# A change to a kernel

A Trainium2 kernel in Tile. Each change is traced through the code before it is run; then its result is given, and at the end why.

## The inputs

From the reference program:

~~~python
kernel_name = 'mk_prb_d2_jaxref_r8_3d2618'
~~~

The reference program's inputs, by name, type and shape:

~~~text
L0_attn_x: float32 [16, 512, 128]
L0_attn_wq_w: float32 [128, 128]
L0_attn_wk_w: float32 [128, 128]
L0_attn_wv_w: float32 [128, 128]
L0_attn_q_norm_w: float32 [128]
L0_attn_k_norm_w: float32 [128]
L0_attn_alpha_w: float32 [1, 8192]
L0_attn_theta_w: float32 [1, 8192]
L0_attn_eta_w: float32 [1, 8192]
L0_attn_mem_w0: float32 [256, 128]
L0_attn_mem_w1: float32 [128, 256]
L0_attn_mem_ln_w: float32 [128]
L0_ffn_conv_w: float32 [128, 128, 3]
L0_ffn_conv_b: float32 [128]
L0_ffn_wqkv: float32 [384, 128]
L0_ffn_bqkv: float32 [384]
L0_ffn_wo: float32 [128, 128]
L0_ffn_bo: float32 [128]
L0_ffn_ln1_g: float32 [128]
L0_ffn_ln1_b: float32 [128]
L0_ffn_gate_w: float32 [128, 8]
L0_ffn_gate_b: float32 [8]
L0_ffn_w1: float32 [8, 128, 512]
L0_ffn_b1: float32 [8, 512]
L0_ffn_w2: float32 [8, 512, 128]
L0_ffn_b2: float32 [8, 128]
L0_ffn_ln2_g: float32 [128]
L0_ffn_ln2_b: float32 [128]
L1_attn_Wqkv_w: float32 [384, 128]
L1_attn_Wqkv_b: float32 [384]
L1_attn_conv_w: float32 [128, 128, 3]
L1_attn_conv_b: float32 [128]
L1_attn_out_w: float32 [128, 128]
L1_attn_out_b: float32 [128]
L1_ffn_gate_weight: float32 [32, 128]
L1_ffn_gate_up_proj: float32 [32, 192, 128]
L1_ffn_down_proj: float32 [32, 128, 96]
~~~

## The kernel

This version passes the check below. Parts that the changes do not touch are left out, as marked.

~~~python
from contextlib import ExitStack
import numpy as np
import concourse.bass as bass
import concourse.tile as tile
from concourse import mybir
from concourse._compat import with_exitstack
F32 = mybir.dt.float32
I32 = mybir.dt.int32
FR = mybir.dt.float32r
BF = mybir.dt.bfloat16
AF = mybir.ActivationFunctionType
ALU = mybir.AluOpType
AX = mybir.AxisListType
P = 128
B, S, D = 16, 512, 128
N = B * S
TB = S // P
CHUNK = 64
NC = S // CHUNK
INTER = 256
HEADS, DH = 16, 8
NG = 4
# ... lines 23 to 26 left out
NTILE = N // P
BASE_LR = 0.01
TURN = 2750
ARRAY = 860
SCALE = 1.0 / float(np.sqrt(DH))
BIG = 3.0e38
XW = D + EXP1
ROWSA = ["qn", "kn", "mln"]
ROWS0 = ["g1", "b1n", "bv0", "bo0"]
ROWSB = ["g2", "b2n", "bv1", "bo1"]
COLS = {"cb0": 0, "bq0": 1, "bk0": 2, "bq1": 3, "bk1": 4, "cb1": 5, "iota": 6, "fb": 7}
NCOLS = 7 + EXP0 * 4
CONST = {"ident": 128, "ones": 128}
CONST0 = {"selp": 128, "mjc": 64, "mc": 8, "w3": 192}
CONST1 = {"tri": 128, "caus": 512, "iotr": 128}
PA = {"wq": 128, "wk": 128, "wv": 128, "mem": 512, "w1T": 256}
PB = {"cw": 384, "wq": 128, "wk": 128, "wv": 128, "wo": 128}
PD = {"wq": 128, "wk": 128, "wv": 128, "cw": 384, "wo": 128, "gw": 32}
def offsets(table):
    out, at = {}, 0
    for name, width in table.items():
        out[name] = (at, at + width)
        at += width
    return out, at
class Pack:
    def __init__(self, t, table):
        self.t, (self.at, _) = t, offsets(table)
    def __call__(self, name):
        lo, hi = self.at[name]
        return self.t[:, lo:hi]
def bc(ap, axis, n):
    u = ap.unsqueeze(axis)
    shape = list(u.shape)
    shape[axis] = n
    return u.to_broadcast(shape)
@with_exitstack
def network(ctx: ExitStack, tc: tile.TileContext, a, out):
    nc = tc.nc
    PSUM = bass.MemoryType.PSUM
    const = ctx.enter_context(tc.tile_pool(name="const", bufs=1))
    dram = ctx.enter_context(tc.tile_pool(name="dram", bufs=1, space=bass.MemoryType.DRAM))
    sm = ctx.enter_context(tc.tile_pool(name="sm", bufs=4))
    acc = dram.tile([N + P, D], F32, name="acc")
    ao = dram.tile([B, P, TB, D], F32, name="ao")
    x1d = dram.tile([2, B, P, S], F32, name="x1d")
    xw = dram.tile([N, XW], F32, name="xw")
    xt = dram.tile([2, B, P, S], F32, name="xt")
    ctab = dram.tile([EXP1 * NTILE, P], F32, name="ctab")
    zrow = dram.tile([2, NH, S], F32, name="zrow")
    rowd = {
        n: [dram.tile([NT8, 2, 32, S], F32, name=f"{n}{i}") for i in range(3)]
        for n in ("rq0", "rk0", "rq1", "rk1", "r2")
    }
    topd = [dram.tile([TB * 16, P], F32, name=f"top{i}") for i in range(4)]
    acc_b = acc[0:N, :].rearrange("(b t p) d -> b p t d", t=TB, p=P)
# ... lines 82 to 85 left out
    def load(pool, name, shape):
        t = pool.tile(shape, F32, bufs=1, name="sb_" + name)
        nc.sync.dma_start(t, a[name])
        return t
    def load_rows(pool, name, names):
        t = pool.tile([P, len(names) * D], F32, bufs=1, name="sb_" + name)
        nc.sync.dma_start(t, a[name].partition_broadcast(P))
        return {n: t[:, i * D : (i + 1) * D] for i, n in enumerate(names)}
    C = Pack(load(const, "const", [P, sum(CONST.values())]), CONST)
# ... lines 95 to 98 left out
    gates0 = [const.tile([P, P], F32, name=f"pr{i}") for i in range(2)]
    for t in gates0:
        nc.gpsimd.memset(t, 0.0)
    nhalf = const.tile([P, 8], F32, name="nhalf")
    nc.gpsimd.memset(nhalf, -0.5)
    phalf = const.tile([P, 1], F32, name="phalf")
    nc.gpsimd.memset(phalf, 0.5)
    totT = const.tile([EXP1, NTILE], F32, name="totT")
    row = load_rows(const, "rowsC", ["gb"])
    def col(name, i=0):
        k = COLS[name] + i
        return cols[:, k : k + 1]
    pools, done, locks, clock, newest, cleared, held, read, cell = {}, {}, set(), [0], [None], [None], [0], [0], []
    lent = set()
    def mark(*m):
        done[m] = clock[0]
    def after(*marks, lag=0):
        while not all(m in done and clock[0] >= done[m] + lag for m in marks):
            yield
    def acquire(name):
        while name in locks:
            yield
        locks.add(name)
    def take(free, got):
        while not free:
            yield
        got.append(free.pop(0))
    def room():
        while held[0] >= pools["work"]:
            yield
    def hold(name):
        held[0] += 1
        return work(name)
    def drop():
        read[0] += 1
    def work(name):
        return pools["ps"].tile([P, 512], F32, tag="work", bufs=pools["work"], name=name)
    def toks(ap):
        return ap.rearrange("p (t d) -> p t d", d=P)
    def flat(ap):
        return ap.rearrange("p t d -> p (t d)")
    load_ns, look_ns, array_ns, at_ffn = [0.0], [0.0], [0.0], [-9]
    def mm(o, lhsT, rhs, start=True, stop=True):
        n = int(np.prod(rhs.shape[1:]))
        if lhsT.dtype == FR:
            load_ns[0] += 0.5 * (0.45 * n + 105)
        else:
            t = 0.42 * n if lhsT.shape[-1] == 32 and n >= P else 2 * max(0.834 * n, 110)
            load_ns[0] += t
            array_ns[0] += t
        nc.tensor.matmul(o, lhsT=lhsT, rhs=rhs, start=start, stop=stop)
    def fill():
        n = int((ARRAY - array_ns[0]) / 1.67) // P * P
        if clock[0] - at_ffn[0] > 2 and n > 0 and held[0] < pools["work"]:
            o = work("fill")
            nc.tensor.matmul(o[:, 0:n], lhsT=ident, rhs=cell[0][:, 0:n], start=True, stop=True)
        array_ns[0] = 0.0
    def rsqrt(dst, src, scale, eps, n):
        t = sm.tile([P, n], F32, tag="rs_t", name="rs_t")
        nc.gpsimd.tensor_scalar(t, src, scale, eps, ALU.mult, ALU.add)
        nc.gpsimd.tensor_tensor(dst, t, nhalf[:, :n], ALU.pow)
    def moments(src, out):
        st = sm.tile([P, TB, 6], F32, tag="ln_st", name="ln_st")
        mv = sm.tile([P, TB, 2], F32, tag="ln_mv", name="ln_mv")
        rs = sm.tile([P, TB], F32, tag="ln_rs", name="ln_rs")
        for t in range(TB):
            nc.vector.bn_stats(st[:, t, :], src[:, t, :])
            nc.vector.bn_aggr(mv[:, t, :], st[:, t, :])
            if t == 1:
                yield
        rsqrt(rs, mv[:, :, 1], 1.0, 1e-5, TB)
        out.append((mv, rs))
        yield
    def layernorm(dst, src, gain=None, shift=None, on=None):
# ... lines 173 to 175 left out
        for t in range(TB):
            (on or (nc.gpsimd,))[t % len(on or (0,))].tensor_scalar(
                dst[:, t, :], src[:, t, :], mv[:, t, 0:1], rs[:, t : t + 1], ALU.subtract, ALU.mult
            )
            if t % 2 == 1:
                yield
        if gain is not None:
            nc.gpsimd.tensor_tensor(dst, dst, bc(gain, 1, TB), ALU.mult)
            yield
            nc.gpsimd.tensor_tensor(dst, dst, bc(shift, 1, TB), ALU.add)
            yield
    def turn4(src, name="tp"):
        tp = work(name)
        for t in range(4):
            nc.tensor.transpose(tp[:, t * P : (t + 1) * P], src(t), ident)
        load_ns[0] += 600
        array_ns[0] += 600
        return tp
    def transpose_tokens(dst, src):
        nc.scalar.copy(dst, turn4(lambda t: src[:, t, :]))
    def rms_rows(dst, y, n, pool):
        ss = sm.tile([P, n], F32, tag="ss", name="ss")
        for t in range(n):
            sq = pool.tile([P, D], F32, tag="junk", name="sq")
            nc.scalar.activation(sq, y[:, t, :], AF.Square, accum_out=ss[:, t : t + 1])
        rsqrt(dst, ss, 1.0 / D, 1e-6, n)
    def ends(stage, name):
        yield from stage
        mark(*name)
    def idle(n):
        for _ in range(n):
            yield
    class Turns:
        def __init__(self, stages):
            self.stages, self.live, self.turn = stages, [], 0
        def run(self, until=None):
            while (self.stages or self.live) and (until is None or not until()):
                self.live += [x[1:] for x in self.stages if x[0] <= self.turn]
                self.stages = [x for x in self.stages if x[0] > self.turn]
                self.live.sort(key=lambda x: x[0])
                newest[0] = cleared[0] = None
                step = lambda x: next(x[1], StopIteration) is not StopIteration
                left = [x for x in self.live if x[0] == 0 and step(x)]
                with ExitStack() as behind:
                    if newest[0] is not None:
                        behind.enter_context(tc.issue_after(newest[0].ins))
                    left += [x for x in self.live if x[0] == 1 and step(x)]
                    if cleared[0] is not None:
                        behind.enter_context(tc.issue_after(cleared[0].ins))
                    left += [x for x in self.live if x[0] > 1 and step(x)]
# ... lines 226 to 233 left out
    def padded_values(pool, i):
        vp = pool.tile([P, TB, HEADS, 32], F32, bufs=1, name=f"vp{i}")
        return ready_values(vp)
    def ready_values(vp):
        nc.gpsimd.memset(vp, 0.0)
        for j in range(2):
            nc.gpsimd.memset(
                vp.rearrange("p t (b j) x -> p (t b) j x", j=2)[:, :, j, 16 * j + DH : 16 * j + DH + 1], 1.0
            )
        free_values.append(vp)
        yield
    def split_rows(p, bias, order, dst):
        yield from acquire("split")
        hi = att.tile([P, S], FR, tag="hi", bufs=1, name="hi")
        lo = att.tile([P, S], FR, tag="lo", bufs=1, name="lo")
        nc.scalar.activation(hi, p, AF.Identity, bias=bias)
        yield
        nc.vector.scalar_tensor_tensor(lo, p, bias, hi.bitcast(F32), ALU.add, ALU.subtract)
        drop()
        at = dst.rearrange("t r (d j) s -> j (t r d) s", j=4)
# ... lines 254 to 257 left out
    def project_values(w, bias, src, vp):
# ... lines 259 to 266 left out
        for j in range(2):
            nc.vector.tensor_tensor(
                v[:, :, :, j, 16 * j : 16 * j + DH], src[:, :, :, j, :], bc(b8[:, :, j, :], 1, TB), ALU.add
            )
        drop()
        yield
    def widths(causal):
        for i in range(TB):
            n = S if not causal else S - i * P
            per = {S: 1, 3 * P: 1, 2 * P: 2, P: 4}[n]
            for t in range(0, NH, per):
                yield i, n, per, t
    def rows_in(slot, c, src_q, src_k):
        q, kx, _ = slot
        for r in range(2):
            for dst, src in ((q, src_q), (kx, src_k)):
                nc.sync.dma_start(
                    dst[64 * r : 64 * r + 32, :, :].bitcast(F32),
                    src[NH * c : NH * c + NH, r].rearrange("t x s -> x t s"),
                )
            nc.sync.dma_start(q[64 * r + 32 : 64 * r + 34, :, :].bitcast(F32), zrow)
    def largest(slot, causal):
        q, k, at = slot
        yield from acquire("p1")
        nm = att.tile([P, TB, 2, NH], F32, tag="nm", bufs=2, name="nm")
        for i, n, per, t in widths(causal):
            qt = TB - 1 - i
            look_ns[0] = {S: 2050, 3 * P: 1800, 2 * P: 2450, P: 3000}[n] if causal else 1750
            s = pools["ps"].tile([P, 2, 512], F32, tag="p1", bufs=pools["p1"], name="s1")
            sv = s[:, :, 0 : per * n].rearrange("p r (i n) -> p r i n", i=per)
            for u in range(per):
                for r in range(2):
                    rr = slice(64 * r, 64 * r + 64)
                    mm(sv[:, r, u, :], q[rr, t + u, qt * P : (qt + 1) * P], k[rr, t + u, :n])
            if causal and per == 1:
                for r in range(2):
                    newest[0] = nc.vector.tensor_tensor_reduce(
                        out=sv[:, r, 0, :], in0=sv[:, r, 0, :], in1=row["caus"][:, S - n :], scale=1.0, scalar=-BIG,
                        op0=ALU.add, op1=ALU.max, accum_out=nm[:, qt, r, t : t + 1],
                    )
            else:
                if causal:
                    dg = sv[:, :, :, n - P : n]
                    nc.vector.tensor_tensor(dg, dg, bc(bc(row["caus"][:, S - P :], 1, per), 1, 2), ALU.add)
                newest[0] = nc.vector.tensor_reduce(nm[:, qt, :, t : t + per], sv, AX.X, ALU.max)
            yield
# ... lines 313 to 317 left out
        nc.vector.scalar_tensor_tensor(
            mp[:, :, :, 1, :].bitcast(FR), nm, -1.0, mp[:, :, :, 0, :], ALU.mult, ALU.subtract
        )
        yield
# ... lines 322 to 324 left out
        m = att.tile([TB * 16, P], FR, tag="m", bufs=1, name="m")
        nc.scalar.copy(m, tp[0 : TB * 16, 0:P])
        nc.sync.dma_start(at, m.bitcast(F32))
        at = at.rearrange("(a r i t) s -> r i t a s", r=2, i=2, t=NH)
# ... lines 329 to 332 left out
    def weighted(slot, vp, c, causal, cn, name):
# ... lines 334 to 338 left out
        def values(heads):
# ... lines 340 to 348 left out
            if kt == TB - 1 and t == NH - 1:
                cs = att.tile([P, S], F32, tag="cs", bufs=1, name="cs")
# ... lines 351 to 353 left out
        def tail(least):
            if not got and "ctx" not in locks:
                locks.add("ctx")
                got.append(pools["ps"].tile([P, 512], F32, tag="ctx", bufs=1, name="pc"))
            if got and len(old) >= least:
                locks.add("values")
                for _ in range(min(len(old) // 4, 2)):
                    values([old.pop(0) for _ in range(4)])
        for i, (kt, n, per, t) in enumerate(widths(causal)):
            while len(old) >= pools["heads"] and not got and "ctx" in locks:
                yield
            s = pools["ps"].tile([P, 2, 512], F32, tag="p2", bufs=pools["p2"], name="s2")
            sv = s[:, :, 0 : per * n].rearrange("p r (i n) -> p r i n", i=per)
            for u in range(per):
                for r in range(2):
                    rr = slice(64 * r, 64 * r + 64)
                    mm(sv[:, r, u, :], k[rr, t + u, kt * P : (kt + 1) * P], q[rr, t + u, S - n :])
            tail(pools["heads"])
            pool = pools["weights"][i % len(pools["weights"])]
            e = pool.tile([P, 2, 512], F32, tag="e", bufs=3, name="e")
# ... lines 374 to 381 left out
            for u in range(per):
                for r in range(2):
                    old.append((kt, n, t + u, r, ev[:, r, u, :]))
                    if pool is not att:
                        lent.add(id(old[-1]))
            yield
# ... lines 388 to 390 left out
    def summed(old, tail, last, c, cnv):
# ... lines 392 to 400 left out
        rec = sm.tile([P, TB * NG, 2], F32, tag="rec", name="rec")
        nc.vector.reciprocal(rec, tv[:, :, :, DH])
        nc.vector.tensor_tensor(cnv[:, :, c], tv[:, :, :, 0:DH], bc(rec, 3, DH), ALU.mult)
        drop()
        yield
    def conv(o, w, src):
        mm(o, w(1), src, stop=False)
        mm(o[:, 1:S], w(0), src[:, 0 : S - 1], start=False, stop=False)
        mm(o[:, 0 : S - 1], w(2), src[:, 1:S], start=False)
    credit, fetched = [0.0], {}
    def fetch1(w1, w2, e):
        w1[e] = ff.tile([P, DFF], F32, tag="ew1", bufs=2, name="ew1")
        nc.sync.dma_start(w1[e], a["ew1"][:, e, :])
    def fetch2(w1, w2, e):
        w2[e] = ff.tile([P, 4, D], F32, tag="ew2", bufs=2, name="ew2")
        nc.sync.dma_start(w2[e], a["ew2"][:, e])
    def fetch0(b):
        x1T = ff.tile([P, S], F32, tag="x1T", bufs=1, name="x1T")
        nc.sync.dma_start(x1T, x1d[1, b])
        fetched[b] = x1T, {}, {}
        fetch1(*fetched[b][1:], 0)
        fetch2(*fetched[b][1:], 0)
    def ffn(b):
        yield from after(("x1", b))
        ac = ff.tile([P, TB, D], F32, tag="x1", bufs=1, name="ac")
        nc.sync.dma_start(flat(ac), x1d[0, b])
        if b not in fetched:
            fetch0(b)
            yield from idle(3)
        x1T, w1, w2 = fetched.pop(b)
        padded = gates0[b % 2]
        pr = padded[:, 0 : TB * EXP0].rearrange("p (t e) -> p t e", e=EXP0)
        prT = ff.tile([P, P], F32, tag="y", bufs=2, name="prT")
        def gate():
# ... lines 435 to 439 left out
            mx = sm.tile([P, TB], F32, tag="mx", name="mx")
            nc.vector.tensor_tensor(pr, pgt, bc(row["gb"][:, 0:EXP0], 1, TB), ALU.add)
            drop()
            nc.vector.tensor_reduce(mx, pr, AX.X, ALU.max)
            nc.vector.tensor_tensor(pr, pr, bc(mx, 2, EXP0), ALU.subtract)
            yield
            nc.scalar.activation(pr, pr, AF.Exp)
            yield
            sp = sm.tile([P, TB], F32, tag="sp", name="sp")
            nc.vector.tensor_reduce(sp, pr, AX.X, ALU.add)
            nc.vector.reciprocal(sp, sp)
            nc.vector.tensor_tensor(pr, pr, bc(sp, 2, EXP0), ALU.mult)
            yield
            yield from room()
            ptp = work("ptp")
            nc.tensor.transpose(ptp[:, 0:P], padded, ident)
            nc.scalar.copy(prT, ptp[:, 0:P])
            yield from idle(2)
            yield from room()
            pb2 = work("pb2")
            mm(pb2, prT, eb2)
            y = ff.tile([P, TB, D], F32, tag="y", bufs=2, name="y")
# ... lines 462 to 465 left out
        def first(i):
            e, f = divmod(i, 4)
            if e + 1 < EXP0 and f < 2:
                (fetch1, fetch2)[f](w1, w2, e + 1)
            ph = work("phe")
            mm(ph, w1[e][:, f * P : (f + 1) * P], x1T)
            hs[i] = ff.tile([P, S], F32, tag="hTe", bufs=3, name="hTe")
            nc.scalar.activation(hs[i], ph, AF.Relu, bias=col("fb", i))
            if i == n - 1 and ("x1", b + 1) in done:
                fetch0(b + 1)
        def second(i):
# ... lines 477 to 485 left out
            if f == 3:
                y = ff.tile([P, TB, D], F32, tag="y", bufs=2, name="y")
# ... lines 488 to 495 left out
        gating, at = gate(), 0
        while at < len(units):
# ... lines 498 to 500 left out
            if pools["pairs"]:
                more = more // 2 * 2 if "values" not in locks or more > 3 else 0
            if credit[0] > -2000:
                more = max(more, int((look_ns[0] - load_ns[0] - 400) / 1000 + 0.7))
# ... lines 505 to 516 left out
    ORDERED = {mybir.EngineType.PE}
    NT = B // 2
    main = ExitStack()
    att = main.enter_context(tc.tile_pool(name="att", bufs=1))
    fa = main.enter_context(tc.tile_pool(name="fa", bufs=2))
    ff = main.enter_context(tc.tile_pool(name="ff", bufs=1))
    ps = main.enter_context(tc.tile_pool(name="psum", bufs=1, space=PSUM))
    pools.update(ps=ps, p1=1, p2=1, work=3, weights=[att], heads=4, pairs=True)
    Wt = Pack(load(fa, "pb", [P, sum(PB.values())]), PB)
    cell.append(Wt.t)
    row.update(load_rows(fa, "rows0", ROWS0))
    free_slots, free_values = [], []
    def score_slot(pool, i, on):
        q = pool.tile([P, NH, S], FR, bufs=1, name=f"qx{i}")
        k = pool.tile([P, NH, S], FR, bufs=1, name=f"kx{i}")
        return ready_slot((q, k, topd[i]), on)
    def ready_slot(slot, on):
        for t, value in zip(slot, (0.0, 1.0)):
            on.memset(t.bitcast(F32), value)
            yield
        free_slots.append(slot)
    fresh = [score_slot(att, i, (nc.gpsimd, nc.vector, nc.gpsimd)[i]) for i in range(3)]
    fresh += [padded_values(att, i) for i in range(2)]
    maxima = [att.tile([P, P], F32, bufs=1, name=f"mp{i}") for i in range(2)]
    for t in maxima:
        nc.gpsimd.memset(t, 0.0)
    th = const.tile([P, NT, NC], F32, name="th")
    gates = const.tile([P, 2, NC], F32, name="gates")
    beta = const.tile([P, NC], F32, name="beta")
    eta = gates[:, 1, :]
    main.enter_context(tc.manual_schedule(engines=ORDERED))
    def logistic(ap):
        nc.vector.tensor_scalar(ap, ap, 0.5, 0.5, ALU.mult, ALU.add)
    def norm0(p0):
        zero = p0.tile([P, D], F32, bufs=1, name="zero")
# ... lines 552 to 555 left out
        xnT = p0.tile([P, N], F32, bufs=1, name="xnT")
        live["xnT"] = xnT
        def one(b):
            xb = p0.tile([P, TB, D], F32, tag="xb", bufs=8, name="xb")
            with ExitStack() as first:
                if b < 4:
                    first.enter_context(tc.high_priority())
                nc.sync.dma_start(xb, x_b[b])
            yield from layernorm(xb, xb, on=(nc.vector,) if b < 4 else (nc.vector, nc.gpsimd))
            yield from room()
            transpose_tokens(xnT[:, b * S : (b + 1) * S], xb)
            nc.sync.dma_start(xt[0, b], xnT[:, b * S : (b + 1) * S])
            mark("xn", b)
            yield
        yield from side(*[one(b) for b in range(B)])
        x_bct = xnT.rearrange("p (bc t) -> p bc t", t=CHUNK)
        w3 = C0("w3").rearrange("p (t g) -> p t g", g=3)
        yield from room()
# ... lines 574 to 578 left out
        gT = p0.tile([3, P], F32, bufs=1, name="gT")
# ... lines 580 to 585 left out
        g3 = p0.tile([P, 3], F32, bufs=1, name="g3")
        nc.vector.tensor_copy(g3, pgt)
        gr = p0.tile([P, 80], F32, bufs=1, name="gr")
# ... lines 589 to 605 left out
    def silu_half(dst, lhs, w):
        yield from room()
        p = hold("pj")
        for t in range(4):
            mm(p[:, t * D : (t + 1) * D], lhs(t), w)
        nc.scalar.activation(dst, p, AF.Tanh)
        yield
        nc.vector.scalar_tensor_tensor(dst, dst, 1.0, p, ALU.add, ALU.mult)
        drop()
        yield
    def side(*parts):
        going, parts = [], list(parts)
        while parts or going:
            if parts:
                going.append(parts.pop(0))
            going = [g for g in going if next(g, StopIteration) is not StopIteration]
            yield
    def timed(*parts):
        parts, at = list(parts), 0
        while parts:
            parts = [(t, g) for t, g in parts if t > at or next(g, StopIteration) is not StopIteration]
            at += 1
            yield
    def scan(s1):
        A = Pack(load(s1, "pa", [P, sum(PA.values())]), PA)
        row.update(load_rows(s1, "rowsA", ROWSA))
        for n in ("wq", "wk", "wv"):
            nc.scalar.mul(A(n), A(n), 0.5)
        mem = A("mem")
        w1, w0T = mem[:, 0:INTER], mem[:, INTER:]
        w1T = A("w1T").rearrange("p (i o) -> p i o", o=D)
        ln = row["mln"]
        surp = s1.tile([P, 2 * INTER], F32, name="surp")
        nc.gpsimd.memset(surp, 0.0)
        sln = s1.tile([P, D], F32, name="sln")
        nc.gpsimd.memset(sln, 0.0)
        def tokens_of(c):
            xc = s1.tile([P, B, CHUNK], F32, tag="gy", name="xc")
            nc.sync.dma_start(xc, xt[0].rearrange("b p (c t) -> c p b t", t=CHUNK)[c])
            return xc.rearrange("p b t -> p (b t)")
        ks = {}
        def project(c):
            xc = tokens_of(c)
            yield from idle(3)
            k = s1.tile([P, NT, D], F32, tag="k", bufs=2, name="k")
            v = s1.tile([P, NT, D], F32, tag="v", bufs=2, name="v")
            def half(dst, w, q):
                return silu_half(
                    flat(dst[:, 4 * q : 4 * q + 4, :]),
                    lambda t: xc[:, (4 * q + t) * P : (4 * q + t + 1) * P], A(w),
                )
            yield from side(half(k, "wk", 0), half(k, "wk", 1), half(v, "wv", 0), half(v, "wv", 1))
            ks[c] = k, v
            mark("read", c)
            rk = sm.tile([P, NT], F32, tag="r_k", name="r_k")
            rms_rows(rk, k, NT, s1)
            yield
            nc.gpsimd.tensor_tensor(k, k, bc(row["kn"], 1, NT), ALU.mult)
            yield
            nc.gpsimd.tensor_tensor(k, k, bc(rk, 2, D), ALU.mult)
            yield
            nc.gpsimd.tensor_tensor(v, k, v, ALU.subtract)
            yield from idle(2)
            mark("keys", c)
        def step(c):
            yield from after(("keys", c))
            k, kv = ks.pop(c)
            eb = s1.tile([P, 2 * INTER + D], F32, tag="eb", name="eb")
            def before():
                yield from idle(4)
                for s_, m_, lo, hi in ((surp, mem, 0, 2 * INTER), (sln, ln, 2 * INTER, 2 * INTER + D)):
                    nc.gpsimd.tensor_scalar(s_, s_, eta[:, c : c + 1], None, ALU.mult)
                    yield
                    nc.gpsimd.tensor_scalar(eb[:, lo:hi], m_, beta[:, c : c + 1], None, ALU.mult)
                    yield
                    nc.gpsimd.tensor_tensor(eb[:, lo:hi], eb[:, lo:hi], s_, ALU.add)
                    yield
            kT = s1.tile([P, NT * P], F32, tag="kT", name="kT")
            h = s1.tile([P, NT, INTER], F32, tag="h", name="h")
            ds = s1.tile([P, NT, INTER], F32, tag="ds", name="ds")
            hT = [s1.tile([P, 2, S], F32, tag=f"hT{q}", name=f"hT{q}") for q in range(2)]
            ry = sm.tile([P, NT], F32, tag="r_y", name="r_y")
            tr = sm.tile([P, NT], F32, tag="tr", name="tr")
            m = sm.tile([P, NT], F32, tag="m", name="m")
            yh = s1.tile([P, NT, D], F32, tag="yh", name="yh")
            g, late = [None, None], {}
            def turned(dst, src, q):
                yield from room()
                nc.scalar.copy(dst[:, q * S : (q + 1) * S], turn4(src))
                yield
            def hidden(q):
                yield from room()
                pp = hold("pp").rearrange("p (t i) -> p t i", i=INTER)
                for t in range(2):
                    mm(pp[:, t, :], kT[:, (2 * q + t) * P : (2 * q + t + 1) * P], w0T)
                hq, dq = h[:, 2 * q : 2 * q + 2, :], ds[:, 2 * q : 2 * q + 2, :]
                sg = s1.tile([P, 2, INTER], F32, tag="sg", bufs=2, name="sg")
                nc.scalar.activation(sg, pp, AF.Tanh, scale=0.5)
                nc.scalar.activation(sg, sg, AF.Copy, scale=0.5, bias=0.5)
                yield
                nc.vector.tensor_tensor(hq, sg, pp, ALU.mult)
                drop()
                nc.gpsimd.tensor_tensor(dq, hq, sg, ALU.mult)
                nc.gpsimd.tensor_tensor(dq, sg, dq, ALU.subtract)
                nc.gpsimd.tensor_tensor(dq, dq, hq, ALU.add)
                yield
            def hidden_turned(q, i):
                yield from room()
                tp = turn4(lambda t: h[:, 4 * q + t, i * P : (i + 1) * P])
                nc.scalar.copy(hT[q][:, i, :], tp)
                yield
            def gradient(q):
                a4 = slice(4 * q, 4 * q + 4)
                yield from room()
                py = toks(work("py"))
                for t in range(4):
                    for i in range(2):
                        mm(
                            py[:, t, :], hT[q][:, i, t * P : (t + 1) * P], w1T[:, i, :], start=(i == 0), stop=(i == 1)
                        )
                yq = yh[:, a4, :]
                nc.scalar.copy(yq, py)
                rms_rows(ry[:, a4], yq, 4, s1)
                gt = s1.tile([P, 2, 4, D], F32, tag=f"hT{q}", name="gt")
                gq, tq = gt[:, 0], gt[:, 1]
                g[q] = gq
                yield from idle(3)
                nc.vector.tensor_tensor(yq, yq, bc(ry[:, a4], 2, D), ALU.mult)
                nc.gpsimd.tensor_tensor(tr[:, a4], ry[:, a4], th[:, a4, c], ALU.mult)
                yield
                nc.vector.tensor_tensor(gq, yq, bc(ln, 1, 4), ALU.mult)
                yield
                nc.vector.tensor_tensor(gq, gq, kv[:, a4, :], ALU.add)
                yield from after(("read", c + 1) if c + 1 < NC else ("read", c))
                if q == 0:
                    late["gy"] = s1.tile([P, NT, D], F32, tag="gy", name="gy")
                gy = late["gy"][:, a4, :]
                yield
                nc.vector.tensor_tensor(gy, gq, yq, ALU.mult)
                yield
                nc.vector.tensor_tensor(tq, gy, bc(ln, 1, 4), ALU.mult)
                yield
                nc.gpsimd.tensor_tensor(gy, gy, bc(th[:, a4, c], 2, D), ALU.mult)
                nc.vector.tensor_reduce(m[:, a4], tq, AX.X, ALU.add)
                nc.vector.tensor_scalar(m[:, a4], m[:, a4], -1.0 / D, None, ALU.mult)
                yield
                nc.vector.tensor_tensor(gq, gq, bc(ln, 1, 4), ALU.mult)
                yield
                nc.vector.tensor_tensor(tq, yq, bc(m[:, a4], 2, D), ALU.mult)
                nc.vector.tensor_tensor(gq, gq, tq, ALU.add)
                yield
# ... lines 757 to 760 left out
            def back(q):
                yield from room()
                pp = hold("pdh").rearrange("p (t i) -> p t i", i=INTER)
                for t in range(2):
                    mm(pp[:, t, :], dyT[:, (2 * q + t) * P : (2 * q + t + 1) * P], w1)
                dq = ds[:, 2 * q : 2 * q + 2, :]
                yield
                nc.vector.tensor_tensor(dq, dq, pp, ALU.mult)
                drop()
                yield
# ... lines 771 to 776 left out
            dyT = s1.tile([P, NT * P], F32, tag="kT", name="dyT")
# ... lines 778 to 783 left out
            for q in range(4):
                for t in range(4):
                    u = 4 * (q % 2) + t
                    lo, l, r = ((0, g[q % 2][:, t, :], h), (INTER, k[:, u, :], ds))[q // 2]
                    mm(pgr[:, lo : lo + INTER], l, r[:, u, :], start=(u == 0), stop=(u == NT - 1))
                yield
            yield from room()
            pln = work("pln")[:, 0:D]
            for t in range(NT):
                mm(pln, ones, gy[:, t, :], start=(t == 0), stop=(t == NT - 1))
            if c + 2 < NC:
                turns.stages.append((turns.turn, 3, project(c + 2)))
            n2 = sm.tile([P, 2], F32, tag="n2", name="n2")
            junk = s1.tile([P, 2 * INTER], F32, tag="sg", bufs=2, name="junk")
            nc.scalar.activation(junk, pgr, AF.Square, accum_out=n2[:, 0:1])
            nc.scalar.activation(junk[:, 0:D], pln, AF.Square, accum_out=n2[:, 1:2])
            gsb = s1.tile([P, 2 * INTER + D], F32, tag="kT", name="gsb")
# ... lines 801 to 804 left out
            n1 = sm.tile([P, 1], F32, tag="n1", name="n1")
# ... lines 806 to 810 left out
            cl = sm.tile([P, 1], F32, tag="cl", name="cl")
            nc.scalar.copy(cl, pn)
            nc.gpsimd.tensor_tensor(cl, cl, phalf, ALU.pow)
            nc.gpsimd.tensor_scalar(cl, cl, 1e-6, None, ALU.add)
            yield from idle(2)
            nc.vector.reciprocal(cl, cl)
            nc.vector.tensor_scalar(cl, cl, 1.0, -1.0, ALU.min, ALU.mult)
            whole, tail = slice(0, 2 * INTER), slice(2 * INTER, 2 * INTER + D)
            nc.vector.scalar_tensor_tensor(mem, gsb[:, whole], cl, eb[:, whole], ALU.mult, ALU.add)
            nc.vector.scalar_tensor_tensor(ln, gsb[:, tail], cl, eb[:, tail], ALU.mult, ALU.add)
            yield
            yield from room()
            nc.vector.scalar_tensor_tensor(surp, gsb[:, whole], cl, surp, ALU.mult, ALU.add)
            nc.vector.scalar_tensor_tensor(sln, gsb[:, tail], cl, sln, ALU.mult, ALU.add)
            pw = work("pw")[:, 0:INTER]
# ... lines 826 to 831 left out
        for c in range(NC):
            yield from step(c)
        def readout(b):
            xb = s1.tile([P, TB, D], F32, tag=("k", "v")[b % 2], bufs=2, name="xb")
            nc.sync.dma_start(xb, x_b[b])
            xT = s1.tile([P, S], F32, tag=("hT0", "kT")[b % 2], name="xTr")
            nc.sync.dma_start(xT, xt[0, b])
            yield from idle(2)
            q = s1.tile([P, TB, D], F32, tag=("yh", "eb", "gy")[b % 3], name="rq")
            yield from silu_half(flat(q), lambda t: xT[:, t * P : (t + 1) * P], A("wq"))
            rq = sm.tile([P, TB], F32, tag="r_q", name="r_q")
            rms_rows(rq, q, TB, s1)
            nc.gpsimd.tensor_tensor(q, q, bc(row["qn"], 1, TB), ALU.mult)
            nc.gpsimd.tensor_tensor(q, q, bc(rq, 2, D), ALU.mult)
            yield from idle(5)
            yield from room()
            qT = s1.tile([P, S], F32, tag="sg", bufs=2, name="qT")
            transpose_tokens(qT, q)
            yield from idle(1)
            hT = s1.tile([P, 2, S], F32, tag=("h", "ds")[b % 2], name="hTq")
            def hidden(i):
                yield from room()
                pp = hold("ppq")
                mm(pp, w0T[:, i * P : (i + 1) * P], qT)
                nc.scalar.activation(hT[:, i, :], pp, AF.Tanh, scale=0.5)
                nc.scalar.activation(hT[:, i, :], hT[:, i, :], AF.Copy, scale=0.5, bias=0.5)
                yield
                nc.vector.tensor_tensor(hT[:, i, :], hT[:, i, :], pp, ALU.mult)
                drop()
                yield
            yield from side(hidden(0), hidden(1))
            yield from room()
            py = toks(work("pyq"))
            for t in range(TB):
                for i in range(2):
                    mm(py[:, t, :], hT[:, i, t * P : (t + 1) * P], w1T[:, i, :], start=(i == 0), stop=(i == 1))
            ry = sm.tile([P, TB], F32, tag="r_yq", name="r_yq")
            y = s1.tile([P, TB, D], F32, tag=("h", "ds")[b % 2], name="yq")
            nc.scalar.copy(y, py)
            rms_rows(ry, y, TB, s1)
            yield from idle(3)
            nc.vector.tensor_tensor(y, y, bc(ry, 2, D), ALU.mult)
            nc.gpsimd.tensor_tensor(y, y, bc(ln, 1, TB), ALU.mult)
            nc.gpsimd.tensor_tensor(y, y, q, ALU.add)
            nc.gpsimd.tensor_tensor(y, y, xb, ALU.add)
            yield from idle(3)
            nc.sync.dma_start(acc_b[b], y)
            yield
        live, b = [], 0
        while live or b < B:
            if b < B:
                live.append(readout(b))
                b += 1
            for _ in range(6):
                live = [g for g in live if next(g, StopIteration) is not StopIteration]
                yield
    live = {}
    def front0(b):
        z = live[0, b] = {}
        yield from after(("xn", b))
        if b == 0:
            xT = live["xnT"][:, 0:S]
        else:
            xT = fa.tile([P, S], F32, tag="st", bufs=2, name="xT")
            nc.sync.dma_start(xT, xt[0, b])
            yield from idle(2)
        yield from room()
        pcv = work("pcv")
        conv(pcv, lambda j: Wt("cw")[:, j * P : (j + 1) * P], xT)
        xcT = z["xcT"] = fa.tile([P, S], F32, tag="xcT", bufs=3, name="xcT")
# ... lines 902 to 912 left out
        z["vp"], = got
        yield from project_values(Wt("wv"), row["bv0"], xcT, z["vp"])
        mark("vals", 0, b)
    def tops(layer, b, i, c):
        yield from after(("rows", layer, b, i))
        got, z = [], live[layer, b]
        yield from take(free_slots, got)
        z[i, c] = got[0]
        rows_in(got[0], c, z["r2"] if i else z["rq"], z["rk"])
        yield from idle(3)
        yield from largest(got[0], layer == 1)
        mark("tops", layer, b, i, c)
    def back(layer, b, i, c):
        yield from after(("tops", layer, b, i, c), lag=5)
        yield from after(("vals", layer, b))
        z = live[layer, b]
        if c == 0:
            z["cn"] = (l1 if layer else fa).tile([P, TB, D], F32, tag="cn", bufs=2, name="cn")
        yield from weighted(z[i, c], z["vp"], c, layer == 1, z["cn"], ("back", layer, b, i, c))
    def post0(b):
# ... lines 933 to 937 left out
        cT = fa.tile([P, S], F32, tag="st", bufs=2, name="cT")
        transpose_tokens(cT, cn)
        yield from idle(2)
        yield from room()
        po = toks(hold("po"))
        for t in range(TB):
            tk = slice(t * P, (t + 1) * P)
            mm(po[:, t, :], cT[:, tk], Wt("wo"), stop=False)
            mm(po[:, t, :], xcT[:, tk], ident, start=False)
        x1 = fa.tile([P, TB, D], F32, tag="x1", bufs=1, name="x1")
        yield
        nc.vector.tensor_tensor(x1, po, bc(row["bo0"], 1, TB), ALU.add)
        drop()
        yield
        yield from layernorm(x1, x1, row["g1"], row["b1n"])
        yield from idle(4)
        nc.sync.dma_start(x1d[0, b], flat(x1))
        yield from room()
        x1T = fa.tile([P, S], F32, tag="st", bufs=2, name="x1T")
# ... lines 957 to 960 left out
    def experts0():
        for b in range(B):
            yield from ffn(b)
    TA = 32
# ... lines 965 to 971 left out
    with tc.tile_pool(name="p0", bufs=1) as p0:
        turns.stages += [(t, 2, stage) for t, stage in zip((0, 8, 22, 2, 24), fresh)]
        stage = norm0(p0)
        turns.stages.append((0, 3, ends(stage, ("norm0",))))
        turns.run(until=lambda: ("norm0",) in done)
    with tc.tile_pool(name="scan", bufs=1) as s1:
        turns.stages.append((turns.turn, 3, ends(scan(s1), ("scan",))))
        turns.run(until=lambda: ("scan",) in done)
    l1 = main.enter_context(tc.tile_pool(name="l1", bufs=2))
    mw = main.enter_context(tc.tile_pool(name="mow", bufs=1))
    D1 = Pack(load(l1, "pd", [P, sum(PD.values())]), PD)
    C1 = Pack(load(l1, "const1", [P, sum(CONST1.values())]), CONST1)
    row.update(load_rows(l1, "rowsB", ROWSB), caus=C1("caus"), tri=C1("tri"))
    for _ in score_slot(l1, 3, nc.gpsimd):
        pass
    for _ in padded_values(l1, 2):
        pass
    pools["pairs"] = True
    def middle(mid, b):
        yield from after(("ffn", b))
        ac = mid.tile([P, TB, D], F32, tag="am", bufs=2, name="am")
        nc.sync.dma_start(flat(ac), x1d[0, b])
        xa = mid.tile([P, TB, D], F32, tag="st", bufs=4, name="xa")
        nc.sync.dma_start(xa, acc_b[b])
        x2 = mid.tile([P, TB, D], F32, tag="st", bufs=4, name="x2")
        yield from idle(2)
        yield from layernorm(x2, ac, row["g2"], row["b2n"])
        nc.gpsimd.tensor_tensor(x2, x2, xa, ALU.add)
        yield from idle(3)
        nc.sync.dma_start(acc_b[b], x2)
        xwt = mid.tile([P, TB, XW], F32, tag="xwt", bufs=1, name="xwt")
        xn2 = xwt[:, :, 0:D]
        yield from layernorm(xn2, x2)
        yield from idle(3)
        yield from room()
        xT = mid.tile([P, S], F32, tag="st", bufs=4, name="xT2")
        transpose_tokens(xT, xn2)
        nc.sync.dma_start(xt[1, b], xT)
        mark("x2", b)
        yield from idle(2)
        yield from room()
        prl = work("prl")[:, 0 : TB * EXP1].rearrange("p (t e) -> p t e", e=EXP1)
        for t in range(TB):
            mm(prl[:, t, :], xT[:, t * P : (t + 1) * P], D1("gw"))
        lg = sm.tile([P, TB, EXP1], F32, tag="lg", name="lg")
        nc.scalar.copy(lg, prl)
        yield
        t8 = sm.tile([P, TB, TOPK], F32, tag="t8", name="t8")
        lr = sm.tile([P, TB, EXP1], F32, tag="lr", name="lr")
# ... lines 1021 to 1026 left out
        nc.vector.tensor_tensor(lr, lr, lg, ALU.not_equal)
        nc.vector.tensor_tensor(lg, lg, bc(t8[:, :, 0], 2, EXP1), ALU.subtract)
        yield
        nc.scalar.activation(lg, lg, AF.Exp)
        yield from room()
        pct = work("pct")[:, 0:P]
        mm(pct, lr.rearrange("p t e -> p (t e)"), row["tri"])
        ct = mid.tile([P, P], F32, tag="st", bufs=4, name="ct")
        nc.scalar.copy(ct, pct)
# ... lines 1036 to 1041 left out
        sw = sm.tile([P, TB], F32, tag="sw", name="sw")
        nc.vector.tensor_reduce(sw, lg, AX.X, ALU.add)
        nc.vector.reciprocal(sw, sw)
        nc.vector.tensor_tensor(xwt[:, :, D:], lg, bc(sw, 2, EXP1), ALU.mult)
        nc.sync.dma_start(xw_b[b], xwt)
        mark("xw", b)
        yield
    def front1(b):
        yield from after(("x2", b))
        got = []
        yield from take(free_values, got)
        z = live[1, b] = {"vp": got[0]}
        xT = l1.tile([P, S], F32, tag="st", bufs=2, name="xT")
        nc.sync.dma_start(xT, xt[1, b])
        yield from idle(3)
        for n, order in (("q", (0, 0, 1, 1)), ("k", (0, 1, 0, 1))):
            yield from room()
# ... lines 1059 to 1062 left out
        mark("rows", 1, b, 0)
        yield from project_values(D1("wv"), row["bv1"], xT, z["vp"])
        mark("vals", 1, b)
    def between(b):
        yield from after(("back", 1, b, 0, 0), ("back", 1, b, 0, 1))
        z = live[1, b]
        yield from room()
        cT = l1.tile([P, S], F32, tag="st", bufs=2, name="cT")
        transpose_tokens(cT, z["cn"])
        yield from idle(2)
        yield from room()
        pq = hold("pq2")
        conv(pq, lambda j: D1("cw")[:, j * P : (j + 1) * P], cT)
        z["r2"] = rowd["r2"][b % 3]
        yield from split_rows(pq, col("cb1"), (0, 0, 1, 1), z["r2"])
        mark("rows", 1, b, 1)
    def last(b):
        yield from after(("back", 1, b, 1, 0), ("back", 1, b, 1, 1))
        z = live.pop((1, b))
        free_values.append(z["vp"])
        yield from room()
        cT = l1.tile([P, S], F32, tag="st", bufs=2, name="cT")
        transpose_tokens(cT, z["cn"])
        yield from idle(2)
        yield from room()
        po = toks(hold("po1"))
        for t in range(TB):
            mm(po[:, t, :], cT[:, t * P : (t + 1) * P], D1("wo"))
        yield
        xo = l1.tile([P, TB, D], F32, tag="st", bufs=2, name="xo")
        nc.vector.tensor_tensor(xo, po, bc(row["bo1"], 1, TB), ALU.add)
        drop()
        if ("counted",) in done:
            nc.sync.dma_start(ao[b], xo)
        else:
            x2 = l1.tile([P, TB, D], F32, tag="st", bufs=2, name="xs")
            nc.sync.dma_start(x2, acc_b[b])
            yield from idle(2)
            nc.gpsimd.tensor_tensor(x2, x2, xo, ALU.add)
            yield from idle(2)
            nc.sync.dma_start(acc_b[b], x2)
            whole.add(b)
        mark("ao", b)
        yield
    whole = set()
    istar = mw.tile([P, EXP1], F32, name="istar")
    base = mw.tile([P, EXP1], F32, name="base")
    tok = mw.tile([P, EXP1], F32, name="tok")
    def moe(mo):
        memE = load(mo, "mske", [EXP1, EXP1])
        cur = totT
        s_ = 1
        while s_ < NTILE:
            nxt = mo.tile([EXP1, NTILE], F32, tag=f"cum{s_}", bufs=1, name=f"cum{s_}")
            nc.vector.tensor_copy(nxt[:, 0:s_], cur[:, 0:s_])
            nc.vector.tensor_tensor(nxt[:, s_:], cur[:, s_:], cur[:, : NTILE - s_], ALU.add)
            cur, s_ = nxt, 2 * s_
        per = 512 // NTILE
        def places(u):
            es = slice(u * per, (u + 1) * per)
            bd = ff.tile([EXP1, per, NTILE], F32, tag="ew1", bufs=2, name="bd")
            nc.vector.tensor_tensor(bd, bc(cur, 1, per), bc(memE[:, es], 2, NTILE), ALU.mult)
            yield
            yield from room()
# ... lines 1127 to 1129 left out
            le = ff.tile([P, per, NTILE], F32, tag="ew2", bufs=2, name="le")
# ... lines 1131 to 1139 left out
        two = mo.tile([EXP1, 2 * NTILE], F32, tag="two", bufs=1, name="two")
        nc.vector.tensor_tensor(two[:, 0:NTILE], cur, totT, ALU.subtract)
        nc.vector.tensor_copy(two[:, NTILE:], cur)
        yield
# ... lines 1144 to 1146 left out
        cumT = mo.tile([P, EXP1], F32, tag="cumT", bufs=1, name="cumT")
        nc.scalar.copy(cumT, pcm)
        def counts(u):
            es = slice(4 * u, 4 * u + 4)
            ct = mo.tile([P, 4, P], F32, tag="ct", bufs=2, name="ct")
            for i in range(2):
                nc.sync.dma_start(ct[i * NTILE : (i + 1) * NTILE], ctab_v[es].rearrange("e i n -> i e n"))
            yield from idle(2)
            nc.scalar.mul(ct[NTILE:], ct[NTILE:], -1.0)
            ge = ff.tile([P, 4, P], F32, tag="hTe", bufs=3, name="ge")
            nc.vector.tensor_tensor(ge, bc(C1("iotr"), 1, 4), bc(cumT[:, es], 2, P), ALU.is_ge)
            yield from after(("placed", 4 * u // per))
            yield
# ... lines 1160 to 1164 left out
            for i in range(4):
                e = 4 * u + i
                lt = mo.tile([P, P], F32, tag="lt", name="lt")
# ... lines 1168 to 1176 left out
        )
        mark("counted")
        nc.vector.scalar_tensor_tensor(tok, istar, float(P), tok, ALU.mult, ALU.add)
        gidf = mo.tile([P, EXP1], F32, tag="gidf", bufs=1, name="gidf")
        nc.vector.tensor_scalar(gidf, tok, float(N - 1), None, ALU.min)
        gidx = mo.tile([P, EXP1], I32, tag="gidx", bufs=1, name="gidx")
        nc.vector.tensor_copy(gidx, gidf)
        inv = mo.tile([P, EXP1], F32, tag="inv", bufs=1, name="inv")
        nc.vector.tensor_scalar(inv, tok, float(N), col("iota"), ALU.is_ge, ALU.mult)
        nc.vector.scalar_tensor_tensor(inv, tok, float(N), inv, ALU.min, ALU.add)
        sidx = mo.tile([P, EXP1], I32, tag="sidx", bufs=1, name="sidx")
        nc.vector.tensor_copy(sidx, inv)
        yield
        def fetch(e2):
            es = slice(2 * e2, 2 * e2 + 2)
            gu = mo.tile([P, 2, 2 * FF1], F32, tag="gu", bufs=3, name="gu")
            nc.sync.dma_start(gu, a["gu"][:, es, :])
            dn = mo.tile([FF1, 2, D], F32, tag="dn", bufs=3, name="dn")
            nc.sync.dma_start(dn, a["dn"][:, es, :])
            xg = mo.tile([P, 2, XW], F32, tag="xg", bufs=3, name="xg")
# ... lines 1197 to 1205 left out
        def pair(e2, gu, dn, xg):
# ... lines 1207 to 1210 left out
            xgT = mo.tile([P, 2, P], F32, tag="xgT", name="xgT")
# ... lines 1212 to 1218 left out
            pgs = ff.tile([FF1, 2, 2, P], F32, tag="y", bufs=2, name="pgs")
            he = mo.tile([FF1, 2, P], F32, tag="he", name="he")
# ... lines 1221 to 1223 left out
            nc.vector.tensor_scalar(he, he, 0.5, 0.5, ALU.mult, ALU.add)
            nc.vector.tensor_tensor(he, he, pgs[:, 0], ALU.mult)
            nc.vector.tensor_tensor(he, he, pgs[:, 1], ALU.mult)
            yield
            yield
            yield from room()
            peo = toks(hold("peo")[:, 0 : 2 * D])
            eo = mo.tile([P, 2, D], F32, tag="eo", name="eo")
            for i in range(2):
                e = 2 * e2 + i
                mm(peo[:, i, :], he[:, i, :], dn[:, i, :])
            yield
            for i in range(2):
                e = 2 * e2 + i
                nc.vector.tensor_scalar(eo[:, i, :], peo[:, i, :], xg[:, i, D + e : D + e + 1], None, ALU.mult)
            drop()
            for i in range(2):
                e = 2 * e2 + i
                if i == 1:
                    yield
                nc.gpsimd.indirect_dma_start(
                    out=acc, out_offset=bass.IndirectOffsetOnAxis(ap=sidx[:, e : e + 1], axis=0),
                    in_=eo[:, i, :], in_offset=None,
                    bounds_check=N + P - 1, oob_is_err=True, compute_op=ALU.add,
                )
            yield
        ahead, going = [], [side(fetch(0), fetch(1))]
        yield from idle(2)
        at = e2 = 0
        while going or e2 < EXP1 // 2:
            if at >= 2 + 7 * e2 // 2 and e2 < EXP1 // 2:
                going.append(pair(e2, *ahead.pop(0)))
                if e2 + 2 < EXP1 // 2:
                    going.append(fetch(e2 + 2))
                e2 += 1
            going = [g for g in going if next(g, StopIteration) is not StopIteration]
            at += 1
            yield
        mark("moe")
    def total(b):
        yield from after(("moe",), ("ao", b))
        if b in whole:
            nc.sync.dma_start(out_b[b], acc_b[b])
            return
        x1 = ff.tile([P, TB, D], F32, tag="hTe", bufs=3, name="fin")
        nc.sync.dma_start(x1, acc_b[b])
        x2 = ff.tile([P, TB, D], F32, tag="hTe", bufs=3, name="fin2")
        nc.sync.dma_start(x2, ao[b])
        yield
        nc.gpsimd.tensor_tensor(x1, x1, x2, ALU.add)
        nc.sync.dma_start(out_b[b], x1)
        yield
    TBB, t0 = 44, 480
    def begun(b, i, c):
        early = 0 if b < B - 1 else 12 if i else 16 + 8 * c
        return t0 + b * TBB + 20 + 66 * i + 11 * c - early
    turns.stages += (
        [(t0 + b * TBB + 14, 4, front1(b)) for b in range(B)]
# ... lines 1282 to 1286 left out
    with tc.tile_pool(name="mid", bufs=1) as mid:
        turns.stages += [(t0 + b * TBB, 4, middle(mid, b)) for b in range(B)]
        pools.update(weights=[att, mid], heads=8)
        turns.run(until=lambda: ("xw", B - 1) in done)
        pools.update(weights=[att], heads=4)
        turns.run(until=lambda: not lent)
    with tc.tile_pool(name="mo", bufs=2) as mo:
        turns.stages.append((turns.turn, 3, moe(mo)))
# ... lines 1295 to 1297 left out
def head_of(t, r):
    return 4 * (2 * (t % 2) + r) + 2 * (t // 4) + (t % 4) // 2
ORDER = [DH * head_of(t, r) + d for t in range(NT8) for r in range(2) for d in range(DH)]
def layouts(i):
# ... lines 1302 to 1323 left out
    rows = {
        "qn": g0("q_norm_w"), "kn": g0("k_norm_w"), "mln": g0("mem_ln_w"),
        "g1": f0("ln1_g"), "b1n": f0("ln1_b"), "g2": f0("ln2_g"), "b2n": f0("ln2_b"),
        "bv0": f0("bqkv")[2 * D :], "bo0": f0("bo"),
# ... lines 1328 to 1382 left out
def kernel(**inputs):
# ... lines 1384 to 1387 left out
    for name, v in layouts(inputs).items():
        arrays[f"in_{name}"] = v
        args[name] = nc.dram_tensor(
            f"in_{name}", v.shape, mybir.dt.from_np(v.dtype), kind="ExternalInput"
        ).ap()
    out = nc.dram_tensor("out_0", (B, S, D), F32, kind="ExternalOutput").ap()
# ... lines 1394 to 1398 left out
~~~

## The check

Each version is built for the chip and then run in the instruction-level simulator with its race detector on. The run must end, and the outputs must be finite and agree with the reference within bounds. A version can fail by a data race, a semaphore race, a deadlock, NaN or inf, wrong values, a read of memory that it has not written, or a refusal by the build. The simulator fills memory that was never written with NaN and refuses most reads of bytes that still belong to an earlier tile. Tile gives a tile its slot at its first write; tiles of one tag take their slots in the order in which the code first writes them, while other ready work may be reordered; a deadlock over slots is found when the kernel is built.

## Change 1, to the kernel above

~~~diff
--- before.py
+++ after.py
@@ -660,12 +660,17 @@
             rk = sm.tile([P, NT], F32, tag="r_k", name="r_k")
             rms_rows(rk, k, NT, s1)
             yield
-            nc.gpsimd.tensor_tensor(k, k, bc(row["kn"], 1, NT), ALU.mult)
-            yield
-            nc.gpsimd.tensor_tensor(k, k, bc(rk, 2, D), ALU.mult)
-            yield
-            nc.gpsimd.tensor_tensor(v, k, v, ALU.subtract)
-            yield from idle(2)
+            halves = [slice(4 * q, 4 * q + 4) for q in range(2)]
+            for a4 in halves:
+                nc.gpsimd.tensor_tensor(k[:, a4, :], k[:, a4, :], bc(row["kn"], 1, 4), ALU.mult)
+                yield
+            for a4 in halves:
+                nc.gpsimd.tensor_tensor(k[:, a4, :], k[:, a4, :], bc(rk[:, a4], 2, D), ALU.mult)
+                yield
+            for a4 in halves:
+                nc.gpsimd.tensor_tensor(v[:, a4, :], k[:, a4, :], v[:, a4, :], ALU.subtract)
+                yield
+            yield
             mark("keys", c)
         def step(c):
             yield from after(("keys", c))
@@ -1080,9 +1085,14 @@
         yield from after(("back", 1, b, 1, 0), ("back", 1, b, 1, 1))
         z = live.pop((1, b))
         free_values.append(z["vp"])
+        early = ("counted",) not in done
         yield from room()
         cT = l1.tile([P, S], F32, tag="st", bufs=2, name="cT")
         transpose_tokens(cT, z["cn"])
+        if early:
+            x2 = l1.tile([P, TB, D], F32, tag="st", bufs=2, name="xs")
+            nc.sync.dma_start(x2, acc_b[b])
+            whole.add(b)
         yield from idle(2)
         yield from room()
         po = toks(hold("po1"))
@@ -1092,16 +1102,13 @@
         xo = l1.tile([P, TB, D], F32, tag="st", bufs=2, name="xo")
         nc.vector.tensor_tensor(xo, po, bc(row["bo1"], 1, TB), ALU.add)
         drop()
-        if ("counted",) in done:
+        if not early:
             nc.sync.dma_start(ao[b], xo)
         else:
-            x2 = l1.tile([P, TB, D], F32, tag="st", bufs=2, name="xs")
-            nc.sync.dma_start(x2, acc_b[b])
-            yield from idle(2)
+            yield
             nc.gpsimd.tensor_tensor(x2, x2, xo, ALU.add)
-            yield from idle(2)
+            yield from idle(4)
             nc.sync.dma_start(acc_b[b], x2)
-            whole.add(b)
         mark("ao", b)
         yield
     whole = set()
@@ -1239,8 +1246,7 @@
             drop()
             for i in range(2):
                 e = 2 * e2 + i
-                if i == 1:
-                    yield
+                yield from idle(1 + i)
                 nc.gpsimd.indirect_dma_start(
                     out=acc, out_offset=bass.IndirectOffsetOnAxis(ap=sidx[:, e : e + 1], axis=0),
                     in_=eo[:, i, :], in_offset=None,
~~~

### Trace

1. The hunks in order.
 - `project(c)`: three full-width GpSimd ops on `k`, `v` (each [128, 8, 128]) become six ops on halves `0:4` and `4:8`. There are seven yields before `mark("keys", c)`, where there were four.
 - `last(b)`, first part: `early` is taken at the start. The `xs` tile (pool `l1`, tag `st`, 2 slots) is loaded from `acc_b[b]` just after `cT`, and `whole.add(b)` moves there.
 - `last(b)`, second part: the branch uses `early`, the add comes one yield after `xo`, and the store four yields later.
 - `pair`: `idle(1 + i)` before each scatter, so one yield for i=0 and two for i=1, where there were none and one.

2. Shapes in `project`. `NT = B // 2` is 8, so the slices 0:4 and 4:8 cover all of it. `bc(row["kn"], 1, 4)` turns [128,128] into [128,4,128]. `rk[:, a4]` is [128,4], and `bc(.., 2, D)` gives [128,4,128]. Each matches `k[:, a4, :]`. All operands are SBUF fp32, which GpSimd may use.

3. Do the halves read stale values? For half 0 the sequence is kn multiply, rk multiply, then `v = k - v`, each on the same bytes; half 1 is identical and disjoint. Tile orders same-tile accesses, so the semaphore between consecutive Pool instructions (the Trainium skill says the eight cores are not ordered by program order) is its work. Each core also touches only its own 16 partitions here. `rk` is written by `rms_rows` through `rsqrt` before the first yield. The arithmetic is unchanged.

4. Can the later `keys` mark stop the scan? `step(c)` opens with `after(("keys", c))`. `project(c + 2)` is staged in step c after `pln`, and it needs nothing from step c+1 to finish. `gradient` waits on `("read", c + 1)`, which is marked before the changed lines. The three added turns are delay. `ks[c]` is still stored before `keys`. `halves` and `a4` are locals of the generator and shadow nothing used there. Closed.

5. New names in `last`. `early` is assigned after the opening `after(...)` and before `room()`. `x2` is created only if `early`, and used only in the `else` of `if not early`. `whole` is defined after the function but before any turn runs it. `total(b)` waits on `("ao", b)` and `("moe",)` before testing `b in whole`, so adding earlier changes no decision of its own.

6. Is `acc_b[b]` written before the early load? `middle` stores `x2` to `acc_b[b]` before `mark("x2", b)`; `front1(b)` waits on that mark, and `last(b)` waits on the two backs of layer 1 with i=1, which follow `front1`. The load comes later in code on the same DRAM tile, so Tile orders it after that store.

7. Could a scatter-add fall between the early load and the store and be lost? Let `counted` be marked at turn T. The latest `last` with `early` true starts at about T. Absent room waits: `cT` and load at 0, matmuls at 2, `xo` at 3, add at 4, store at 8, so about T+8. On the other side, after `counted` there is a yield (T+1), `idle(2)` (T+3), and `at >= 2` admits the first pair at T+5. Inside `pair` the printed part alone has two yields, a room wait, one yield after `peo`, and now `idle(1)`: four yields, so the first scatter is no earlier than T+9 on printed lines. The left-out start of `pair` does transposes and gate products and can only add turns. The store is therefore coded before the scatter, and Tile keeps that order on `acc`. The margin is thin only if `room()` stalls `last` by more than the hidden turns. The added `idle(1)` and the early test fit each other.

8. Can the three `st` tiles jam two slots? Within one `last`: `cT` slot A, `xs` slot B, `xo` needs a release. The `po` matmuls are the last readers of `cT`; they need neither `xs` nor `xo`, so A frees and `xo` takes it. The add needs both tiles, both are held, and the store frees B. Alone it is closed.

9. With another stage between? Suppose `front1` first writes its `xT` between `xs` and `xo`. It waits for A, freed by `po`. PE is in code order under `ORDERED`, so a cycle needs xT's matmul before `po`. `xT` is followed by `idle(3)` and `room()`, while `po` follows `cT` by `idle(2)` and `room()`, so an `xT` coded after `cT` reaches PE later unless room favours it. If `between` puts its `cT` there, its conv likewise comes two turns plus room after. With `po` first, `xT` gets A, and `xo` waits until `project_values` has read `xT`. Meanwhile `po` keeps one of three `work` banks and the other two rotate, so PE proceeds.

10. How likely is the overlap? `head_of` with two rows and two `c` groups gives NH = 4, hence `widths(True)` takes 4+4+2+1 = 11 turns. `tops(1, b, 1, 1)` begins at 44b+20+66+11 = 44b+97, ends near +111, and its back finishes near +130 to +138. That is phase about −2 to 6 of batch b+3, whose `front1` starts at phase 14. `between` falls near +66, phase 22. So the four-turn interval from `xs` to `xo` mostly misses both, though the start turns of `last` are in left-out lines.

11. An `xT` first written before `cT`? Then `xs` waits for the release of whichever finishes first, and `xo` for the next. `po` depends on neither, and the PE work of `front1` does not need `xo`. This costs time only.

12. `pair` delay: `eo` has two slots, and pairs start every 3.5 turns. The first scatter now comes one yield after the `tensor_scalar` ops and the second two more. A later `eo` write waits on the scatter that reads the slot, and the scatter needs only `sidx` and `acc`. `drop()` comes before the delays, so no PSUM count is held. `mark("moe")` still follows the draining of `going`. Scatters into `acc` stay in one order under Tile.

13. Weighing. No certain fault was found. The riskiest new access is the early load of `acc_b[b]`, and the line that closes it is `early = ("counted",) not in done` together with the turns that `pair` needs before its first scatter. Second is slot pressure on `st`, closed by `po` freeing `cT` before its rivals' matmuls. The forecast is a pass, with a residual risk of a build deadlock over `st`, then of a lost update.

Verdict before the run: it passes the check (chance of passing: 77 in 100).

### Result

The version deadlocked.

~~~text
DeadlockException: Deadlock detected!
Tile x1T_18088 (needed by I-18089, InstDMACopy from kernel.py::419) is waiting for a slot of tag 'x1T' (without tag= or offset=, a tile's tag is its name) of pool 'ff' (bufs=1); all of that tag's slots are held by x1T_16621.
Tile ew1_17188 (needed by I-17189, InstDMACopy from kernel.py::413) is waiting for a slot of tag 'ew1' (without tag= or offset=, a tile's tag is its name) of pool 'ff' (bufs=2); all of that tag's slots are held by ew1_16741, ew1_16935.
Tile ac_18258 (needed by I-18259, InstDMACopy from kernel.py::426) is waiting for a slot of tag 'x1' of pool 'ff' (bufs=1); all of that tag's slots are held by ac_16720.
Tile am_20281 (needed by I-20282, InstDMACopy from kernel.py::998) is waiting for a slot of tag 'am' (without tag= or offset=, a tile's tag is its name) of pool 'mid' (bufs=2); all of that tag's slots are held by am_17587, am_18938.
Tile xo_16993 (needed by I-16994, InstTensorTensor from kernel.py::1103) is waiting for a slot of tag 'st' of pool 'l1' (bufs=2); all of that tag's slots are held by xT_16910, xs_16902.
Tile phe_17071 (needed by I-17072, InstMatmult from kernel.py::149) is waiting for a slot of tag 'work' of pool 'psum' (bufs=3); all of that tag's slots are held by pjk_17061, po1_16958, pye_17066.
Tile ew2_17225 (needed by I-17226, InstDMACopy from kernel.py::416) is waiting for a slot of tag 'ew2' (without tag= or offset=, a tile's tag is its name) of pool 'ff' (bufs=2); all of that tag's slots are held by ew2_16747, ew2_16975.
If the tiles on a line above must be live at the same time, raise bufs= for their tag or give some of them another tag.
  line 1400, in kernel: with tile.TileContext(nc) as tc:
~~~

## Trying a fix

`xo_16993` waits for an `st` slot of `l1`; `xs_16902` and `xT_16910` hold both. The early load takes the second slot, and when `po` frees `cT`, `xT` of `front1`, coded before `xo`, takes the first. `xo` alone releases `po1_16958`, so one `work` bank stays taken, with `pjk_17061` and `pye_17066` in the others. `phe_17071` needs a bank, while the projections that release `xT` come later on the ordered PE. Thus the banks do not rotate as step 9 assumed. Likely `pye` awaits later expert products, and `pjk` a Vector read behind a later maximum. The moved `xs` line set this off. The evacuation of `po` must need no third slot: add it into `xs`, then add the bias. A separate tag would cost space.

~~~diff
--- before.py
+++ after.py
@@ -1100,6 +1100,6 @@
             mm(po[:, t, :], cT[:, t * P : (t + 1) * P], D1("wo"))
         yield
-        xo = l1.tile([P, TB, D], F32, tag="st", bufs=2, name="xo")
-        nc.vector.tensor_tensor(xo, po, bc(row["bo1"], 1, TB), ALU.add)
+        xo = x2 if early else l1.tile([P, TB, D], F32, tag="st", bufs=2, name="xo")
+        nc.vector.tensor_tensor(xo, po, x2 if early else bc(row["bo1"], 1, TB), ALU.add)
         drop()
         if not early:
@@ -1107,5 +1107,5 @@
         else:
             yield
-            nc.gpsimd.tensor_tensor(x2, x2, xo, ALU.add)
+            nc.gpsimd.tensor_tensor(x2, x2, bc(row["bo1"], 1, TB), ALU.add)
             yield from idle(4)
             nc.sync.dma_start(acc_b[b], x2)
~~~

The early path now uses two `st` tiles. `xs` follows `cT` with no yield between, so at worst it takes the slot that `po` frees; emptying `po` then needs that load but no third slot. No space is added, only the order of two sums changes. Risks are a `between` tile first written while `xs` is still held, whose convolution would stall PE, and a scatter coded before the store. Both look unlikely, so a pass is expected. Chance of passing: 77 in 100.

The patched version passed the check.

The run confirms that two `st` tiles on the early path remove this cycle; the patched version was not run on a chip. It cures the fault. `po` now keeps its bank until the load of `xs` lands. "the projections that release `xT` come later" is too wide: `pjk_17061`, by its name the k projection, precedes `phe_17071`; `project_values`, which `front1` calls after it, also reads `xT`. The reasons for `pye` and `pjk` were guesses at left-out lines.

## Why change 1 failed

The rule, from the check's description and the message, is that a tile without a free slot of its tag holds back its first write, and with it the bank which that write drains. Before the change `xs` was first written after `xo`, so `xo` could take the slot that the `po` matmuls freed. A late `xs` directly delayed a load, an add and a store, and its own first write drains no bank.

On a chip. The build stops while the instructions are being ordered, so no program exists and nothing reaches a chip.

The trace in hindsight. Step 9 set up the exact case, `xT` between `xs` and `xo`, and closed it with "`po` keeps one of three `work` banks and the other two rotate, so PE proceeds". Its premise that "a cycle needs xT's matmul before `po`" is false: the cycle runs through the bank that `po` keeps. Step 13 repeats the error with "closed by `po` freeing `cT` before its rivals' matmuls". The other two banks were taken to drain while PE stands still. The printed code shows three banks, PE in code order, a `drop()` that counts at emission, and `issue_after` edges that can tie drains to later reductions.

Step 10 estimated that the interval "mostly misses" `front1`, yet it admits that the start turns are not printed; the ids show that it met it. It also left out that `last` returns `z["vp"]` to `free_values`, from which `front1` draws, so a `front1` waiting in `take` can resume just as `last` begins. Step 11 is unsafe for the failing version: with `xT` held first, `xs` can take the slot that `cT` leaves, and `xo` again waits for `xT` with `po1` full (not run). The patch removes that wait too. Step 8 holds for one `last` alone.

The lost scatter of step 7, which step 13 names as the second residual risk, appears in no message. The patched version keeps the early load, and its run reports neither a race nor wrong values; a scatter coded between the load and the store would be ordered, and so could show only as wrong values.

To carry over. When the first write of a tile is moved above that of the tile that drains a PSUM bank and both share a tag, check whether another stage can take the remaining slot. If it can, check whether its release needs matmuls that come later on an in-order PE than one waiting for a bank of the same tag.
